# A change to a kernel

A Trainium2 kernel in raw Bass. Each change is traced through the code before it is run; then its result is given, and at the end why.

## The inputs

From the reference program:

~~~python
kernel_name = 'mk_vit_tower_d1_tok_img256_a38d9d'
~~~

The reference program's inputs, by name, type and shape:

~~~text
x: float32 [2, 1, 4096, 256]
L0_tok_d_gamma_batched: float32 [4096, 4096]
L0_tok_Wq: float32 [256, 256]
L0_tok_bq: float32 [256]
L0_tok_Wk: float32 [256, 256]
L0_tok_bk: float32 [256]
L0_tok_Wv: float32 [256, 256]
L0_tok_bv: float32 [256]
L0_tok_Wo: float32 [256, 256]
L0_tok_bo: float32 [256]
L0_tok_prelu_a: float32 []
L0_attn_gamma: float32 [256]
L0_attn_beta: float32 [256]
L0_attn_Wq: float32 [256, 256]
L0_attn_Wk: float32 [256, 256]
L0_attn_Wv: float32 [256, 256]
L0_attn_Wg: float32 [256, 256]
L0_attn_bg: float32 [256]
L0_attn_Wo: float32 [256, 256]
L0_attn_bo: float32 [256]
L0_ffn_attention_mask: float32 [8, 1, 1, 4096]
L0_ffn_wr: float32 [256, 1]
L0_ffn_br: float32 [1]
L0_ffn_w1: float32 [256, 1024]
L0_ffn_b1: float32 [1024]
L0_ffn_w2: float32 [1024, 256]
L0_ffn_b2: float32 [256]
~~~

## The kernel

This version passes the check below. Parts that the changes do not touch are left out, as marked.

~~~python
from contextlib import ExitStack
import concourse.bass as bass
from concourse import mybir
P = 128
CH = 512
TPC = CH // P
GT = 2
RG = 4
RP = 4
EPS = 1e-5
HEADS = 8
EXTRA = 3
# ... lines 13 to 22 left out
class Program:
    def __init__(self, nc, ctx, ins, out, batches, tokens, width, heads, hidden):
        self.nc, self.ctx, self.ins, self.out = nc, ctx, ins, out
        self.B, self.T, self.D, self.H, self.F = batches, tokens, width, heads, hidden
        self.KD = width // P
        self.NC = tokens // CH
# ... lines 29 to 33 left out
    def sem(self, name):
        if name not in self.used:
            self.used[name] = self.ctx.enter_context(self.nc.semaphore(name))
        return self.used[name]
def early(c, n):
    return isinstance(c, int) and c < n
def past(eng, sem, n):
    if not early(n, 1):
        eng.wait_ge(sem, n)
def sb(nc, ctx, name, shape, dt=F32):
    return ctx.enter_context(nc.sbuf_tensor(name, shape, dt))
def ps(nc, ctx, name, shape=(P, CH), dt=F32):
    return ctx.enter_context(nc.psum_tensor(name, list(shape), dt))
def setup_weights(pr, W, ident, work):
    nc, ins, KD, D = pr.nc, pr.ins, pr.KD, pr.D
    with ExitStack() as ctx:
# ... lines 50 to 56 left out
        (qk_loaded, vo_loaded, bq_ld, bk_ld, bv_ld, made, rows, prod, kept, hi_ok, lo_ok) = (
            pr.sem("w_" + n) for n in ("qk_loaded", "vo_loaded", "bq_ld", "bk_ld", "bv_ld", "consts", "rows", "products",
# ... lines 59 to 70 left out
        def _(pool):
# ... lines 72 to 78 left out
            for k in range(KD):
                nc.gpsimd.tensor_scalar(bq_rows[:, k, :], ones[:, :], wq_b[:, k, D:D + 1], None, ALU.mult).then_inc(rows, 1)
                nc.gpsimd.tensor_scalar(bv_rows[:, k, :], ones[:, :], bv1[:, k, 0:1], None, ALU.mult).then_inc(rows, 1)
# ... lines 82 to 117 left out
        def _(pe):
            pe.wait_ge(qk_loaded, 32)
            pe.wait_ge(bq_ld, 32)
            for j in range(KD):
                for k in range(KD):
                    mm = pe.matmul(pa[j][:, 0:D + 2], wkT[:, k, j * P:(j + 1) * P], wq_b[:, k, :], start=k == 0,
                                   stop=k == KD - 1)
                mm.then_inc(prod, 1)
            pe.wait_ge(bk_ld, 32)
            for j in range(KD):
                for k in range(KD):
                    mm = pe.matmul(pb[:, 2 * j:2 * j + 2], wq_b[:, k, j * P:(j + 1) * P], bk2[:, k, :],
                                   start=j == 0 and k == 0, stop=k == KD - 1, skip_group_check=True)
            mm.then_inc(prod, 1)
            pe.wait_ge(vo_loaded, 32)
            for j in range(KD):
                for k in range(KD):
                    mm = pe.matmul(pv[j][:, 0:D], wvT[:, k, j * P:(j + 1) * P], wo[:, k, :], start=k == 0, stop=k == KD - 1)
            mm.then_inc(prod, 1)
# ... lines 137 to 147 left out
def query_tiles(work, KD):
    return [work[:, (RP + i * KD) * CH:(RP + (i + 1) * KD) * CH].rearrange("p (k t) -> p k t", k=KD) for i in (1, 0)]
def tokenizer(pr, W, ident, scratch, work, value_bias):
    nc, ins, D, KD, NC, ST, NG = pr.nc, pr.ins, pr.D, pr.KD, pr.NC, pr.ST, pr.NG
    assert KD == 2 and NG % RG == 0 and NC % 2 == 0 and pr.B == 2 and RG * GT * CH == 2 * 2 * TPC * D
    PAIRS = NC // 2
    TURN_Y, RECTIFY, MOMENTS, NORM, SPLIT_X = 4, 5, 7, 10, 12
    TURN_MN, KEEP_MN = (max(n, ST * m // 16) for n, m in ((15, 10), (15, 12)))
    ROUTE = TURN_MN - 1
    with ExitStack() as ctx:
# ... lines 158 to 160 left out
        gate = sb(nc, ctx, "gate", [P, RG, GT, CH])
        p32 = work[:, 0:RP * CH].rearrange("p (i t) -> p i t", i=RP)
        h_sb = work[:, RP * CH:RP * CH + TPC * D].rearrange("p (j d) -> p j d", j=TPC)
        x32 = query_tiles(work, KD)
        x_hi, x_lo = W["x_hi"], W["x_lo"]
        p_hi, p_lo = (sb(nc, ctx, n, [P, 2, CH], F32R) for n in ("p_hi", "p_lo"))
        vf = sb(nc, ctx, "vf", [P, TPC, D + 2])
        yT = sb(nc, ctx, "yT", [P, KD, CH])
        mn_sb = sb(nc, ctx, "mn_sb", [P, TPC, D])
        mT_hi, mT_lo = (sb(nc, ctx, n, [P, KD, CH], F32R) for n in ("mT_hi", "mT_lo"))
# ... lines 171 to 176 left out
        S, Y, TR = pr.banks[0:2], pr.banks[2:4], pr.banks[4:8]
        KP, VP, G = S, [Y[0], Y[1], TR[0], TR[1]], [S[0], S[1], Y[0], Y[1]]
        pr.last_mnT = (mT_hi[:, :, :].bitcast(F32), mT_lo[:, :, :].bitcast(F32))
# ... lines 180 to 284 left out
        def _(act):
# ... lines 286 to 288 left out
            def keep_y(Q):
                past(act, y_turned, Q)
                act.wait_ge(ret_done, (Q + 1) * ST)
                for m in range(KD):
                    nc.scalar.activation(yT[:, m, :], Y[m][:, :], ACT.Identity,
                                         bias=W["bo_col"][:, m:m + 1]).then_inc(y_evac, 1)
# ... lines 295 to 299 left out
            for b in range(pr.B):
                def project(c, J, h):
# ... lines 302 to 311 left out
                    for m in range(KD):
                        act.wait_ge(k_evac, J * 2 + m + 1)
                        nc.scalar.activation(kt_hi[:, m, bass.ds(c * CH, CH)], p32[:, 2 * h + m, :],
# ... lines 315 to 319 left out
                def attend(c, M, h):
                    for i in range(ST):
                        if i == 1 and not early(c, 1):
                            keep_y(M - 1)
# ... lines 324 to 330 left out
                    if is_last(c):
                        if b < pr.B - 1:
                            split_x(0, 0, xp_ld[0], (b + 1) * PAIRS + 1, xp_hi)
                            keep_y(M)
                chunks(act, b, attend)
            def gram(c, h):
# ... lines 337 to 341 left out
                if early(c, 1):
                    keep_y(END - 1)
# ... lines 344 to 347 left out
        def _(dve):
# ... lines 349 to 352 left out
            def rectify(Q, part):
                for i in range(2):
                    if part == 0:
# ... lines 356 to 359 left out
                        nc.vector.tensor_scalar(mn_sb[:, 2 * i:2 * i + 2, :], TR[i][:, :], 0.0, W["prelu"][:, 0:1],
                                                ALU.min, ALU.mult).then_inc(neg_ok, 1)
                    else:
                        dve.wait_ge(neg_ok, Q * 2 + i + 1)
                        nc.vector.scalar_tensor_tensor(h_sb[:, 2 * i:2 * i + 2, :], TR[i][:, :], 0.0,
                                                       mn_sb[:, 2 * i:2 * i + 2, :], ALU.max, ALU.add).then_inc(h_ok, 1)
# ... lines 366 to 373 left out
            def norm(Q, part):
                dve.wait_ge(rstd_ok, Q + 1)
                for j in (2 * part, 2 * part + 1):
                    nc.vector.tensor_scalar(mn_sb[:, j, :], h_sb[:, j, :], mv[:, j, 0:1], rstd[:, j:j + 1],
                                            ALU.subtract, ALU.mult).then_inc(z_ok, 1)
            def route(Q, b, c, j):
# ... lines 380 to 383 left out
                nc.vector.tensor_tensor_reduce(out=h_wr[:, :], in0=h_sb[:, j, :], in1=W["wr"][:, :], scale=1.0, scalar=0.0,
                                               op0=ALU.mult, op1=ALU.add, accum_out=hw_now[:, j:j + 1]).then_inc(hw_ok, 1)
# ... lines 386 to 395 left out
            for b in range(pr.B):
                def project(c, J, h):
                    def low_k(m):
                        dve.wait_ge(k_hi_ok, J * 2 + m + 1)
                        nc.vector.tensor_tensor(kt_lo[:, m, bass.ds(c * CH, CH)], p32[:, 2 * h + m, :],
                                                kt_hi[:, m, bass.ds(c * CH, CH)].bitcast(F32),
# ... lines 402 to 406 left out
                    for j in range(TPC):
                        past(dve, v_lo_ok, J * TPC + j - 3)
                        dve.wait_ge(vp, J * TPC + j + 1)
                        nc.vector.tensor_tensor(vf[:, j, :], VP[j][:, 0:D + 2], W["v_bias"][:, :],
                                                ALU.add).then_inc(v_evac, 1)
# ... lines 412 to 419 left out
                def attend(c, M, h):
# ... lines 421 to 424 left out
                    for i in range(ST):
# ... lines 426 to 432 left out
                        nc.vector.scalar_tensor_tensor(p32[:, i % RP, :], S[i % 2][:, :], d_col[:, i:i + 1],
                                                       gate[:, g % RG, j, :], ALU.add, ALU.mult).then_inc(mul_done, 1)
# ... lines 435 to 471 left out
        def _(pool):
            nc.gpsimd.memset(power[:, :], -0.5).then_inc(power_ok, 1)
            def scale(Q):
                pool.wait_ge(mv_ok, (Q + 1) * TPC)
                pr.stand_alone(pool)
                nc.gpsimd.tensor_scalar(spread[:, :], mv[:, :, 1], 1.0 + EPS, EPS * EPS, ALU.mult,
                                        ALU.add).then_inc(spread_ok, 1)
# ... lines 479 to 482 left out
                for j in range(TPC):
                    nc.gpsimd.tensor_tensor(mn_sb[:, j, :], mn_sb[:, j, :], W["gamma"][:, :],
                                            ALU.mult).then_inc(scaled, 1)
                for j in range(TPC):
                    pool.wait_ge(scaled, Q * TPC + j + 1)
                    nc.gpsimd.tensor_tensor(mn_sb[:, j, :], mn_sb[:, j, :], W["beta"][:, :], ALU.add).then_inc(mn_ok, 1)
                for j in range(TPC):
                    nc.gpsimd.tensor_tensor(h_sb[:, j, :], h_sb[:, j, :], W["attn_bo"][:, :], ALU.add).then_inc(hb_ok, 1)
# ... lines 491 to 506 left out
        def _(pe):
# ... lines 508 to 525 left out
            for b in range(pr.B):
                def project(c, J, h):
                    pe.wait_ge(xp_lo, J + 1)
                    for m in range(KD):
# ... lines 530 to 532 left out
                        for k in range(KD):
                            for w, x in split_products(W["a_hi"][:, k, cols], W["a_lo"][:, k, cols],
                                                       x_hi[:, h, k, :], x_lo[:, h, k, :]):
                                n += 1
                                mm = pe.matmul(KP[m][:, :], w, x, start=n == 1, stop=n == 3 * KD)
                        mm.then_inc(kp, 1)
# ... lines 539 to 543 left out
                    for j in range(TPC):
# ... lines 545 to 547 left out
                        for k in range(KD):
                            for x, w in split_products(x_hi[:, h, k, rows], x_lo[:, h, k, rows],
                                                       W["vo_hi"][:, k, :], W["vo_lo"][:, k, :]):
                                n += 1
                                mm = pe.matmul(VP[j][:, 0:D + 2], x, w, start=n == 1, stop=n == 3 * KD)
                        mm.then_inc(vp, 1)
# ... lines 554 to 556 left out
                def retain(M, i):
# ... lines 558 to 560 left out
                    for m in range(KD):
                        cols = slice(m * P, (m + 1) * P)
                        for n, (v, p) in enumerate(split_products(v_hi[:, i, cols], v_lo[:, i, cols],
                                                                  p_hi[:, i % 2, :], p_lo[:, i % 2, :])):
                            mm = pe.matmul(Y[m][:, :], v, p, start=i == 0 and n == 0, stop=i == ST - 1 and n == 2)
                    mm.then_inc(ret_done, 1)
                def attend(c, M, h):
                    pe.wait_ge(xm_lo, M + 1)
                    for i in range(ST):
# ... lines 570 to 574 left out
                        for k in range(KD):
                            for w, x in split_products(kt_hi[:, k, rows], kt_lo[:, k, rows],
                                                       x_hi[:, h, k, :], x_lo[:, h, k, :]):
                                n += 1
                                mm = pe.matmul(S[i % 2][:, :], w, x, start=n == 1, stop=n == 3 * KD)
                        mm.then_inc(scores, 1)
# ... lines 581 to 596 left out
            def gram(c, h):
# ... lines 598 to 601 left out
                for j in range(TPC):
# ... lines 603 to 610 left out
                    for m in range(KD):
# ... lines 612 to 615 left out
                        mm = pe.matmul(G[2 + m][:, 0:D], high, g_lo[:, h, 1, tile], start=False, stop=False, skip_group_check=True)
                    if early(c, 1) and j == 0:
                        turn_y(END - 1)
                mm.then_inc(g_done, 1)
            gram_chunks(pe, gram)
def start_mix(pr, W2, heads_in, M, scratch, last_mnT):
    nc, ins, D, KD, END = pr.nc, pr.ins, pr.D, pr.KD, pr.B * pr.NC
# ... lines 623 to 645 left out
    def _(pool):
# ... lines 647 to 656 left out
        for k in range(KD):
            nc.gpsimd.tensor_tensor(heads_in["o_wr"][:, k, :], heads_in["o"][:, k, 0:D], W2["wr"][:, :], ALU.mult).then_inc(o_wr, 1)
        pool.wait_ge(pr.sem("hw_o_sum"), 2)
        nc.gpsimd.tensor_copy(heads_in["o"][:, :, D + 1:D + 2], heads_in["o"][:, :, D:D + 1]).then_inc(o_wr, 1)
        nc.gpsimd.tensor_scalar(W2["sum_wr"][:, :], W2["sum_wr"][:, :], -1.0, None, ALU.mult).then_inc(o_wr, 1)
# ... lines 662 to 669 left out
    def _(dve):
        nc.vector.tensor_reduce(W2["sum_wr"][:, :], W2["wr"][:, :], AX_X, ALU.add).then_inc(pr.sem("hw_o_sum"), 1)
        dve.wait_ge(o_wr, KD)
        nc.vector.tensor_reduce(heads_in["o"][:, :, D], heads_in["o_wr"][:, :, :], AX_X, ALU.add).then_inc(pr.sem("hw_o_sum"), 1)
# ... lines 674 to 686 left out
def values_and_gates(pr, pe, W2, M, c, h, j, gates_free=()):
# ... lines 688 to 690 left out
    for w, bank, sem, b in (("v", V[1], vv, 1), ("v", V[0], vv, 0), ("g", GB[0], gg, 0), ("g", GB[1], gg, 1)):
# ... lines 692 to 696 left out
        for k in range(pr.KD):
            for ww, x in split_products(W2[w + "_hi"][:, k, cols], W2[w + "_lo"][:, k, cols],
                                        M["m_hi"][:, h, b, k, :], M["m_lo"][:, h, b, k, :]):
                i += 1
                mm = pe.matmul(bank[:, :], ww, x, start=i == 1, stop=i == 3 * pr.KD)
        mm.then_inc(sem, 1)
def head_weights(pr, W2, heads_in, grams, banks, M):
    nc, D, KD, B = pr.nc, pr.D, pr.KD, pr.B
# ... lines 705 to 708 left out
    TP = [b[:, :].rearrange("p (m n) -> p m n", m=KD) for b in banks[0:3]]
# ... lines 710 to 714 left out
    def _(pe):
        pe.wait_ge(kept, 4)
        for i, (g0, c0, w) in enumerate(((0, 0, wk), (0, 0, wq), (0, D, wq), (0, D, wk), (2, 0, wk), (2, 0, wq))):
            if i >= 3:
                pe.wait_ge(prod_ok, i - 2)
            for m in range(KD):
                for k in range(KD):
                    mm = pe.matmul(TP[i % 3][:, m, :], grams[:, g0 + k, c0 + m * P:c0 + (m + 1) * P], w[:, k, :],
                                   start=m == 0 and k == 0, stop=k == KD - 1, skip_group_check=True)
            mm.then_inc(tp, 1)
        pe.wait_ge(made, 2 + P // head)
        for i, of in enumerate((0, 0, 1, 2, 3, 3)):
            pe.wait_ge(prod_ok, i + 1)
            for j in range(KD):
                for m in range(KD):
                    at = 4 * of + 2 * j
                    mm = pe.matmul(colp[:, at:at + 2], prod[:, i, m, j * P:(j + 1) * P], heads_in["ones"][:, :],
                                   start=i == 0 and j == 0 and m == 0, stop=m == KD - 1 and i not in (0, 4),
                                   skip_group_check=True)
        mm.then_inc(col_ok, 1)
# ... lines 735 to 738 left out
    def _(dve):
# ... lines 740 to 744 left out
        for i, w in enumerate((wq, wk, wk, wq, wq, wk)):
            dve.wait_ge(tp, i + 1)
            nc.vector.tensor_tensor(prod[:, i], TP[i % 3][:, :, :], w[:, :, :], ALU.mult).then_inc(prod_ok, 1)
# ... lines 748 to 752 left out
        nc.vector.tensor_tensor(top[:, :, :], att[:, :, 0, :], att[:, :, 1, :], ALU.max).then_inc(step, 1)
        dve.wait_ge(step, 2)
        for t in range(2):
            nc.vector.tensor_tensor(shifted[:, :, t, :], att[:, :, t, :], top[:, :, :], ALU.subtract).then_inc(step, 1)
        dve.wait_ge(exp_ok, 1)
        nc.vector.tensor_tensor(total[:, :, :], expd[:, :, 0, :], expd[:, :, 1, :], ALU.add).then_inc(step, 1)
        dve.wait_ge(step, 5)
        nc.vector.reciprocal(inv[:, :, :], total[:, :, :]).then_inc(step, 1)
        dve.wait_ge(step, 6)
        for t in range(2):
            nc.vector.tensor_tensor(W2["att"][:, :, t, :], expd[:, :, t, :], inv[:, :, :], ALU.mult).then_inc(step, 1)
        dve.wait_ge(step, 8)
    @block.scalar
    def _(act):
        act.wait_ge(step, 4)
        nc.scalar.activation(expd[:, :, :, :], shifted[:, :, :, :], ACT.Exp, scale=scale).then_inc(exp_ok, 1)
def mix(pr, W2, M, products, room, scratch, router, mlp_raw, W3, L):
    nc, ins, D, KD, NC = pr.nc, pr.ins, pr.D, pr.KD, pr.NC
    with ExitStack() as ctx:
        m_hi, m_lo = M["m_hi"], M["m_lo"]
        h_in, rows = (room[n] for n in ("h_in", "rows"))
        late = sb(nc, ctx, "late", [P, 8 * CH])
        base, stats, mv, spread, rstd1, w_raw, w_mid, power = (L[n] for n in (
            "base", "stats", "mv", "spread", "rstd_plus1", "w_raw", "w_mid", "power"))
        og_hi, og_lo = (sb(nc, ctx, n, [P, 2, 2, KD, CH], F32R) for n in ("og_hi", "og_lo"))
        t1, o32, g_sb, og32 = (late[:, i * 2 * CH:(i + 1) * 2 * CH].rearrange("p (i t) -> p i t", i=2)
                               for i in range(4))
        (vv, gg, t_ok, g_ok, o_ok, og_ok, ogh_ok, ogl_ok, op, h2_ok, st_ok, mv_ok, sp_ok, rs_ok, r1_ok, sh_ok,
         raw_ok, mid_ok, w_ok, w_kept, power_ok, raw_ld) = (pr.sem("mx_" + n) for n in (
            "vv", "gg", "t_ok", "g_ok", "o_ok", "og_ok", "ogh_ok", "ogl_ok", "op", "h2_ok", "st_ok", "mv_ok", "sp_ok",
            "rs_ok", "r1_ok", "sh_ok", "raw_ok", "mid_ok", "w_ok", "w_kept", "power_ok", "raw_ld"))
        base_ok = [pr.sem(f"mx_base_ok{s}") for s in range(2)]
        h_ld, m_ld = ([pr.sem(f"mx_{n}{h}") for h in range(2)] for n in ("h_ld", "m_ld"))
        st_x = [[pr.sem(f"mx_st_x{s}{h}") for h in range(2)] for s in range(2)]
        ffn_parts = [(x, slice(i * n, (i + 1) * n)) for x, n in (("w1", KD // 2), ("w2", pr.F // P // 2)) for i in range(2)]
        out_rows = pr.out.rearrange("b (c j p) d -> b c p j d", p=P, j=TPC)
        block = pr.block
        last = {}
        def rstd(h, s):
            return rows[:, h, s, :, D]
        def shift(h, s):
            return rows[:, h, s, :, D + 1]
        def chunks(step):
            for c in range(NC + 2):
                step(c, c % 2)
        def within(c, back=0):
            return 0 <= c - back < NC
        @block.sync
        def _(sp):
            def load_m(c, h):
                past(sp, gg, c * 4 - 4)
                for b in range(2):
                    for m, x in ((m_hi, "hi"), (m_lo, "lo")):
                        sp.dma_start(m[:, h, b].bitcast(F32), scratch["mT_" + x][b, c]).then_inc(m_ld[h], 16)
            def store(c, h, s):
# ... lines 808 to 810 left out
                sp.wait_ge(base_ok[s], (c + 1) * TPC)
                sp.dma_start(out_rows[s, c], base[:, h, s]).then_inc(st_x[s][h], 16)
            def step(c, h):
                if within(c, -1):
                    load_m(c + 1, 1 - h)
                if within(c):
                    past(sp, h2_ok, c * 4 - 4)
# ... lines 818 to 830 left out
        def _(act):
            def norm(c, h, s):
                past(act, st_x[s][h], c // 2 * 32)
                act.wait_ge(sh_ok, c * 2 + s + 1)
                for j in range(TPC):
                    nc.scalar.activation(base[:, h, s, j, :], rows[:, h, s, j, 0:D], ACT.Identity,
                                         bias=rows[:, h, s, j, D + 1:D + 2],
                                         scale=rstd1[:, h, s, j:j + 1]).then_inc(base_ok[s], 1)
            def blend(c, j):
# ... lines 840 to 842 left out
                past(act, o_ok, n)
# ... lines 844 to 847 left out
                for s in range(2):
                    act.wait_ge(gg, n + s + 1)
                    nc.scalar.activation(g_sb[:, s, :], GB[s][:, :], ACT.Sigmoid,
                                         bias=W2["bg_col"][:, j:j + 1]).then_inc(g_ok, 1)
# ... lines 852 to 879 left out
        def _(dve):
            def mixed(c, j):
                V, _ = mix_banks(M, c, j)
                for s in range(2):
                    n = c * 4 + 2 * j + s
                    past(dve, og_ok, n - 1)
                    dve.wait_ge(t_ok, n + 1)
                    nc.vector.scalar_tensor_tensor(o32[:, s, :], V[0][:, :], W2["att"][:, s, 0, j:j + 1], t1[:, s, :],
                                                   ALU.mult, ALU.add).then_inc(o_ok, 1)
            def low(c, h, j):
                for s in range(2):
                    dve.wait_ge(ogh_ok, c * 4 + 2 * j + s + 1)
                    nc.vector.tensor_tensor(og_lo[:, h, s, j, :], og32[:, s, :], og_hi[:, h, s, j, :].bitcast(F32),
                                            ALU.subtract).then_inc(ogl_ok, 1)
            def moments(c, h, s):
                n = c * 2 + s
                dve.wait_ge(h_ld[h], c // 2 * 32 + 32)
                past(dve, st_x[s][h], c // 2 * 32)
                for i in range(2):
                    dve.wait_ge(op, 2 * n + i + 1)
                    nc.vector.tensor_tensor(rows[:, h, s, 2 * i:2 * i + 2, 0:D], products[:, 2 * i:2 * i + 2, 0:D],
                                            h_in[:, h, s, 2 * i:2 * i + 2, :], ALU.add).then_inc(h2_ok, 1)
                nc.vector.tensor_tensor(w_raw[:, h, s, :], products[:, :, D], W2["h_router"][:, s, c * TPC:(c + 1) * TPC],
                                        ALU.add).then_inc(raw_ok, 1)
                for j in range(TPC):
                    dve.wait_ge(h2_ok, 2 * n + j // 2 + 1)
                    pr.stand_alone(dve)
                    nc.vector.bn_stats(stats[:, h, s, j, :], rows[:, h, s, j, 0:D]).then_inc(st_ok, 1)
                for j in range(TPC):
                    dve.wait_ge(st_ok, n * TPC + j + 1)
                    pr.stand_alone(dve)
                    nc.vector.bn_aggr(mv[:, h, s, j, :], stats[:, h, s, j, :]).then_inc(mv_ok, 1)
            def route(c, h, s):
                n = c * 2 + s
                dve.wait_ge(mv_ok, (n + 1) * TPC)
                dve.wait_ge(raw_ok, n + 1)
                nc.vector.scalar_tensor_tensor(w_mid[:, h, s, :], mv[:, h, s, :, 0], W2["sum_wr"][:, 0:1], w_raw[:, h, s, :],
                                               ALU.mult, ALU.add).then_inc(mid_ok, 1)
                dve.wait_ge(rs_ok, n + 1)
                dve.wait_ge(mid_ok, n + 1)
                nc.vector.tensor_tensor(rows[:, h, s, :, D + 2], w_mid[:, h, s, :], rstd(h, s), ALU.mult).then_inc(w_ok, 1)
                nc.vector.tensor_tensor(router[:, s, c * TPC:(c + 1) * TPC], w_mid[:, h, s, :], rstd(h, s),
                                        ALU.mult).then_inc(w_kept, 1)
# ... lines 923 to 948 left out
        def _(pool):
# ... lines 950 to 960 left out
            for q in range(STEPS):
                step = float(16 ** (STEPS - 1 - q))
                nc.gpsimd.memset(W3["step"][:, q, :], step).then_inc(made, 1)
                nc.gpsimd.tensor_scalar(W3["grid"][:, q], W3["index"][:, 1:PIV + 1].unsqueeze(2).to_broadcast([P, PIV, pr.ST]),
                                        step, None, ALU.mult).then_inc(made, 1)
            nc.gpsimd.tensor_copy(W3["column"][:, :], W3["index"][:, 0:pr.ST]).then_inc(made, 1)
            nc.gpsimd.tensor_copy(W3["row"][:, :], W3["index"][:, P:P + 1]).then_inc(made, 1)
            pool.wait_ge(made, 6 + 2 * STEPS)
            nc.gpsimd.tensor_scalar(W3["not_last"][:, :], W3["row"][:, :], float(P - 1), None, ALU.is_lt).then_inc(made, 1)
# ... lines 970 to 975 left out
            def gated(c, j):
                for s in range(2):
                    n = c * 4 + 2 * j + s
                    past(pool, ogl_ok, n - 1)
                    pool.wait_ge(o_ok, n + 1)
                    pool.wait_ge(g_ok, n + 1)
                    nc.gpsimd.tensor_tensor(og32[:, s, :], o32[:, s, :], g_sb[:, s, :], ALU.mult).then_inc(og_ok, 1)
            def scale(c, h, s):
# ... lines 984 to 986 left out
                nc.gpsimd.tensor_scalar(spread[:, h, s, :], mv[:, h, s, :, 1], EPS, None, ALU.add).then_inc(sp_ok, 1)
# ... lines 988 to 991 left out
                nc.gpsimd.tensor_tensor(shift(h, s), mv[:, h, s, :, 0], rstd(h, s), ALU.mult).then_inc(r1_ok, 1)
                nc.gpsimd.tensor_scalar(rstd1[:, h, s, :], rstd(h, s), 1.0, None, ALU.add)
                pool.wait_ge(r1_ok, n + 1)
                pr.stand_alone(pool)
                nc.gpsimd.tensor_scalar(shift(h, s), shift(h, s), -1.0, None, ALU.mult).then_inc(sh_ok, 1)
# ... lines 997 to 1002 left out
                    scale(c - 1, 1 - h, 0)
                if within(c):
                    gated(c, 1)
                if 2 <= c <= len(ffn_parts) + 1:
                    x, part = ffn_parts[c - 2]
                    pool.wait_ge(pr.sem("mw_hi"), c - 1)
                    nc.gpsimd.tensor_tensor(W3[x + "_lo"][:, part, :], mlp_raw[x][:, part, :],
                                            W3[x + "_hi"][:, part, :].bitcast(F32), ALU.subtract).then_inc(pr.sem("mw_lo"), 1)
                if c < 4:
                    spread_lanes(c)
            chunks(step)
            last["scale"] = lambda: scale(NC - 1, (NC - 1) % 2, 1)
        @block.tensor
        def _(pe):
            def project(c, h, s):
                n = c * 2 + s
                pe.wait_ge(ogl_ok, c * 4 + 3 + s)
                past(pe, h2_ok, n * 2)
                past(pe, raw_ok, n)
                for j in range(TPC):
                    tokens = slice(j * P, (j + 1) * P)
                    i = 0
                    for k in range(KD):
                        for x, w in split_products(og_hi[:, h, s, k, tokens], og_lo[:, h, s, k, tokens],
                                                   W2["o_hi"][:, k, :], W2["o_lo"][:, k, :]):
                            mm = pe.matmul(products[:, j, 0:D + 2], x, w, start=i == 0, stop=i == 3 * KD - 1)
                            i += 1
                    if j % 2 == 1:
                        mm.then_inc(op, 1)
            def step(c, h):
                if within(c) and c > 0:
                    pe.wait_ge(m_ld[h], c // 2 * 64 + 64)
                    if c == 1:
                        pe.wait_ge(o_ok, 2)
                        values_and_gates(pr, pe, W2, M, c, h, 0, (1, 2))
                    else:
                        pe.wait_ge(o_ok, c * 4)
# ... lines 1040 to 1042 left out
                if within(c) and c > 0:
                    pe.wait_ge(o_ok, c * 4 + 2)
# ... lines 1045 to 1050 left out
PIV = 15
ABOVE = 131072.0
class TopRows:
    TURNS = 2 * STEPS + 3
    def __init__(self, pr, W2, W3, router, sbuf, K):
        self.pr, self.W2, self.W3, self.router, self.K = pr, W2, W3, router, K
        ST = pr.ST
        Q = self.Q = pr.T // 2 // P
        self.w_br, self.key_f, self.low_f, self.scaled, self.full, self.no, self.place_f = (
            sbuf("top_" + n, [P, ST]) for n in ("w_br", "key", "low", "scaled", "full", "no", "place_f"))
# ... lines 1061 to 1067 left out
        self.of, self.cum, self.rank = (sbuf("top_" + n, [P, 2, ST]) for n in ("of", "cum", "rank"))
# ... lines 1069 to 1084 left out
    def dve_keys(self, b):
# ... lines 1086 to 1089 left out
        link(v.tensor_scalar(self.w_br[:, :], self.router[:, b, :], self.W2["br"][:, 0:1], None, ALU.add))
        bits = self.w_br[:, :].bitcast(I32)
# ... lines 1092 to 1101 left out
    def dve_count(self, q):
# ... lines 1103 to 1105 left out
        with self.pr.nc.allow_low_precision("counts up to 32"):
            v.tensor_reduce(self.counts[:, :], self.passed[:, :, :], AX_X, ALU.add).then_inc(self.counted, 1)
    def dve_advance(self, b, q):
# ... lines 1109 to 1111 left out
        link(v.scalar_tensor_tensor(self.reach[:, :], self.CB[b][:, 0:PIV], float(self.K), self.W3["step"][:, q % STEPS, :],
                                    ALU.is_ge, ALU.mult, accum_out=self.digit[:, 0:1]))
# ... lines 1114 to 1116 left out
        link(v.tensor_tensor(found[:, :], found[:, :], self.digit[:, :], ALU.add))
        if q == STEPS - 1:
            link(v.tensor_scalar(self.scaled[:, :], self.key_f[:, :], found[:, 0:1], ABOVE, ALU.subtract, ALU.mult))
            link(v.scalar_tensor_tensor(self.full[:, :], self.scaled[:, :], ABOVE, self.low_f[:, :], ALU.min, ALU.add))
            link(v.tensor_scalar(self.left[:, :], self.full[:, :], 0.0, 65535.0, ALU.max, ALU.min))
            self.dve_count(q + 1)
    def dve_ranks(self):
        v, link, ST = self.pr.nc.vector, self.link, self.pr.ST
        for i, op in enumerate((ALU.is_gt, ALU.is_equal)):
            link(v.tensor_scalar(self.of[:, i, :], self.full[:, :], self.low_found[:, 0:1], None, op))
        for i in range(2):
            link(v.tensor_tensor_scan(self.cum[:, i, :], self.zero[:, :], self.of[:, i, :], 0.0, ALU.add, ALU.add))
        with self.pr.nc.allow_low_precision("counts up to 32"):
            link(v.tensor_copy(self.of_b[:, 0:2 * ST], self.of[:, :, :]))
            link(v.tensor_copy(self.earlier_b[:, 2 * ST:2 * ST + 2], self.cum[:, 0, ST - 1:ST].to_broadcast([P, 2])))
            v.tensor_tensor(self.earlier_b[:, 0:2 * ST], self.cum[:, :, :], self.of[:, :, :], ALU.subtract).then_inc(self.counted, 1)
        link(v.tensor_tensor(self.no[:, :], self.of[:, 0, :], self.of[:, 1, :], ALU.add))
        link(v.tensor_scalar(self.no[:, :], self.no[:, :], -float(self.pr.T), float(self.pr.T), ALU.mult, ALU.add))
    def dve_places(self, b):
# ... lines 1136 to 1138 left out
        link(v.tensor_tensor(self.rank[:, 0, :], ties[:, 0:ST], self.of[:, 0, :], ALU.mult))
        link(v.scalar_tensor_tensor(self.rank[:, 1, :], ties[:, ST:2 * ST], self.n_above[:, 0:1], self.of[:, 1, :],
                                    ALU.add, ALU.mult))
        link(v.tensor_tensor(self.place_f[:, :], self.rank[:, 0, :], self.rank[:, 1, :], ALU.add))
        link(v.tensor_tensor(self.place[:, :], self.place_f[:, :], self.no[:, :], ALU.add))
# ... lines 1144 to 1150 left out
        columns = v.tensor_tensor(self.numbers[:, 0:Q, :], self.in_tile[:, :, :],
                                  self.W3["column"][:, :].unsqueeze(1).to_broadcast(shape), ALU.mult)
# ... lines 1153 to 1155 left out
        else:
            link(columns)
            link(v.tensor_scalar(self.numbers[:, Q:2 * Q, :], self.in_tile[:, :, :], self.W3["row"][:, 0:1], None, ALU.mult))
    def act_rows(self):
        nc, Q = self.pr.nc, self.Q
        nc.scalar.wait_ge(self.tiled, 1)
        nc.scalar.activation(self.numbers[:, Q:2 * Q, :], self.in_tile[:, :, :], ACT.Copy,
                             scale=self.W3["row"][:, 0:1]).then_inc(self.row_ok, 1)
# ... lines 1164 to 1169 left out
    def dve_list(self, b):
        v, Q = self.pr.nc.vector, self.Q
        v.wait_ge(self.summed, (b + 1) * self.TURNS)
        self.link(v.tensor_scalar(self.low_part[:, :], self.CB[b][:, Q:2 * Q], 1.0, float(b * self.pr.T), ALU.mult, ALU.add))
        v.scalar_tensor_tensor(self.rows[:, b, :], self.CB[b][:, 0:Q], float(P), self.low_part[:, :],
                               ALU.mult, ALU.add).then_inc(self.rows_ok, 1)
# ... lines 1176 to 1188 left out
    def pe_turn(self, b, i):
        pe, ST, ones, before = self.pr.nc.tensor, self.pr.ST, self.W3["ones"][:, :], self.W3["before"][:, :]
        pe.wait_ge(self.counted, b * self.TURNS + i + 1)
        if i < 2 * STEPS:
            mm = pe.matmul(self.CB[b][:, 0:PIV], ones, self.counts[:, :], start=True, stop=True)
        elif i == 2 * STEPS:
            pe.matmul(self.TIES[b][:, 0:2 * ST + 2], before, self.of_b[:, :], start=True, stop=False)
            mm = pe.matmul(self.TIES[b][:, 0:2 * ST + 2], ones, self.earlier_b[:, :], start=False, stop=True)
        else:
# ... lines 1198 to 1200 left out
            for t in range(part * ST // 2, (part + 1) * ST // 2):
                mm = pe.matmul(self.CB[b][:, 0:2 * self.Q], self.in_lane[:, :, t], self.numbers[:, :, t], start=t == 0,
                               stop=t == ST - 1)
        mm.then_inc(self.summed, 1)
def mlp(pr, W2, W3, ident, scratch, router, last_chunk):
    nc, ins, D, KD, ST, F, B = pr.nc, pr.ins, pr.D, pr.KD, pr.ST, pr.F, pr.B
    FT = F // P
    K = max(1, int(0.5 * pr.T))
    NU = pr.T // 2 // CH
    U = B * NU
    LAG, NORM, TURN, SPLIT, HELD = 2, 0, 4, 5, 3
    assert FT == 8 and NU == 4 and B == 2 and K == NU * CH
    with ExitStack() as ctx:
        top = TopRows(pr, W2, W3, router, lambda n, shape, dt=F32: sb(nc, ctx, n, shape, dt), K)
        taken, xn = sb(nc, ctx, "taken", [P, HELD, TPC, D + EXTRA]), sb(nc, ctx, "xn", [P, 2, TPC, D])
        x_hi, x_lo = (sb(nc, ctx, n, [P, 2, KD, CH], F32R) for n in ("fx_hi", "fx_lo"))
        a_hi, a_lo = (sb(nc, ctx, n, [P, 2, CH], F32R) for n in ("act_hi", "act_lo"))
        act32 = sb(nc, ctx, "act32", [P, 2, CH])
        y, b2 = sb(nc, ctx, "y", [P, TPC, D]), sb(nc, ctx, "b2", [P, 2, D])
        w_br = sb(nc, ctx, "w_row_br", [P, 2, TPC])
        out_sb = sb(nc, ctx, "out_sb", [P, 2, TPC, D])
        YB, HB, TR = pr.banks[0:2], pr.banks[4:6], pr.banks[6:8]
        (turned, hi_ok, lo_ok, h1, gelu_ok, ah_ok, al_ok, y_done, y_kept, xn_ok, base_ok, wb_ok, out_ok, b2_ld) = (
# ... lines 1224 to 1229 stand in the diff
        all_rows = scratch["rows"].rearrange("b c j p e -> (b c j p) e")
        up_to = [all_rows[0:(b + 1) * pr.T] for b in range(B)]
        out_rows = pr.out.rearrange("b t d -> (b t) d")
        def offsets(u, j):
            return bass.IndirectOffsetOnAxis(ap=top.rows[:, u // NU, (u % NU) * TPC + j:(u % NU) * TPC + j + 1], axis=0)
        def landed(u):
            return (u // HELD + 1) * 16
        def stored(eng, b):
            for h in range(2):
                eng.wait_ge(st_x[b][h], 16 * pr.NC)
        @block.sync
        def _(sp):
            for b in range(B):
                stored(sp, b)
            for i in range(2):
                sp.dma_start(b2[:, i, :], ins["ffn_b2"].partition_broadcast(P)).then_inc(b2_ld, 16)
        @block.gpsimd
        def _(pool):
            def gather(u):
# ... lines 1249 to 1251 left out
                past(pool, out_ok, (u - HELD + 1) * TPC)
                for j in range(TPC):
                    nc.gpsimd.indirect_dma_start(taken[:, u % HELD, j, :], None, up_to[u // NU], offsets(u, j)).then_inc(
                        x_ld[u % HELD][j], 16)
            def scatter(u):
                for j in range(TPC):
                    pool.wait_ge(out_ok, u * TPC + j + 1)
                    nc.gpsimd.indirect_dma_start(out_rows, offsets(u, j), out_sb[:, u % 2, j, :], None).then_inc(
                        st_out[u % 2], 16)
            def base(u):
                pool.wait_ge(xn_ok, (u + 1) * TPC)
                nc.gpsimd.tensor_tensor(taken[:, u % HELD, :, 0:D], taken[:, u % HELD, :, 0:D], xn[:, u % 2, :, :],
                                        ALU.add).then_inc(base_ok, 1)
            gather(0)
            last_chunk["scale"]()
            for u in range(1, HELD):
                gather(u)
            base(0)
            for u in range(U):
                if u + 1 < U:
                    base(u + 1)
                scatter(u)
                if u + HELD < U:
                    gather(u + HELD)
            for h in range(2):
                pool.wait_ge(st_out[h], U // 2 * TPC * 16)
        @block.scalar
        def _(act):
# ... lines 1280 to 1283 left out
            def norm(u, j):
                act.wait_ge(x_ld[u % HELD][j], landed(u))
                if j == 0:
                    past(act, turned, u - 1)
                    past(act, base_ok, u - 1)
                row = taken[:, u % HELD, j]
                nc.scalar.activation(xn[:, u % 2, j, :], row[:, 0:D], ACT.Identity, bias=row[:, D + 1:D + 2],
                                     scale=row[:, D:D + 1]).then_inc(xn_ok, 1)
# ... lines 1292 to 1298 left out
            for u in range(U):
                for j in range(FT):
                    act.wait_ge(h1, u * FT + j + 1)
                    past(act, al_ok, u * FT + j - 1)
                    nc.scalar.activation(act32[:, j % 2, :], HB[j % 2][:, :], ACT.Gelu_apprx_tanh,
                                         bias=W3["b1"][:, j:j + 1]).then_inc(gelu_ok, 1)
                    past(act, y_done, u * FT + j - 1)
                    act.wait_ge(gelu_ok, u * FT + j + 2)
                    nc.scalar.activation(a_hi[:, j % 2, :], act32[:, j % 2, :], ACT.Copy).then_inc(ah_ok, 1)
                    if NORM <= j < NORM + TPC and u + 1 < U:
                        norm(u + 1, j - NORM)
                    if j == SPLIT and u + 1 < U:
                        split(u + 1)
        @block.vector
        def _(dve):
            def split(u):
                for k in range(KD):
                    dve.wait_ge(hi_ok, u * KD + k + 1)
                    nc.vector.tensor_tensor(x_lo[:, u % 2, k, :], TR[k][:, :], x_hi[:, u % 2, k, :].bitcast(F32),
                                            ALU.subtract).then_inc(lo_ok, 1)
            def weigh(u):
                h = u % 2
                for j in range(TPC):
                    dve.wait_ge(x_ld[u % HELD][j], landed(u))
                nc.vector.tensor_scalar(w_br[:, h, :], taken[:, u % HELD, :, D + 2], W2["br"][:, 0:1], None, ALU.add).then_inc(wb_ok, 1)
                if u % NU == NU - 1:
# ... lines 1325 to 1330 stand in the diff
                for i in range(2):
                    nc.vector.tensor_tensor(y[:, 2 * i:2 * i + 2, :], YB[i][:, :], b2[:, :, :], ALU.add).then_inc(y_kept, 1)
            def give(u):
                h = u % 2
                past(dve, st_out[h], (u // 2) * TPC * 16)
                dve.wait_ge(wb_ok, u + 1 + (u + 1) // NU)
                dve.wait_ge(base_ok, u + 1)
                for j in range(TPC):
                    dve.wait_ge(y_kept, u * 2 + j // 2 + 1)
                    nc.vector.scalar_tensor_tensor(out_sb[:, h, j, :], y[:, j, :], w_br[:, h, j:j + 1],
                                                   taken[:, u % HELD, j, 0:D],
                                                   ALU.mult, ALU.add).then_inc(out_ok, 1)
            def search(g):
                n = g // 2
# ... lines 1345 to 1357 left out
            split(0)
            last_chunk["route"]()
            dve.wait_ge(pr.sem("mx_w_kept"), B * pr.NC)
            for u in range(U):
                for j in range(FT):
                    dve.wait_ge(ah_ok, u * FT + j + 1)
                    nc.vector.tensor_tensor(a_lo[:, j % 2, :], act32[:, j % 2, :], a_hi[:, j % 2, :].bitcast(F32),
                                            ALU.subtract).then_inc(al_ok, 1)
                    if j == 0 and u > 0:
                        if u == 1:
                            dve.wait_ge(b2_ld, 32)
                        keep_y(u - 1)
                    if j == 1 and u > 0:
# ... lines 1371 to 1381 stand in the diff
                past(pe, lo_ok, u * KD)
                for j in range(TPC):
                    pe.wait_ge(xn_ok, u * TPC + j + 1)
                    for k in range(KD):
                        t = pe.transpose(TR[k][:, j * P:(j + 1) * P], xn[:, u % 2, j, k * P:(k + 1) * P], ident[:, :])
                t.then_inc(turned, 1)
            def second(u, j):
                pe.wait_ge(al_ok, u * FT + j + 1)
                if j == 0:
                    past(pe, y_kept, u * 2)
                for t in range(TPC):
                    rows = slice(t * P, (t + 1) * P)
                    for n, (a, w) in enumerate(split_products(a_hi[:, j % 2, rows], a_lo[:, j % 2, rows],
                                                              W3["w2_hi"][:, j, :], W3["w2_lo"][:, j, :])):
# ... lines 1396 to 1401 stand in the diff
            turn(0)
            pe.wait_ge(pr.sem("mx_h2_ok"), 4 * pr.NC)
            pe.wait_ge(pr.sem("mx_raw_ok"), 2 * pr.NC)
            pe.wait_ge(pr.sem("mw_lo"), 4)
            for u in range(U):
                pe.wait_ge(hi_ok, (u + 1) * KD)
                for j in range(FT):
                    past(pe, gelu_ok, u * FT + j if u * FT + j > 1 else 0)
                    cols = slice(j * P, (j + 1) * P)
                    high = [(W3["w1_" + n][:, k, cols], x_hi[:, u % 2, k, :]) for k in range(KD) for n in ("hi", "lo")]
                    low = [(W3["w1_hi"][:, k, cols], x_lo[:, u % 2, k, :]) for k in range(KD)]
                    for n, (w, x) in enumerate(high + low):
                        if j == 0 and n == len(high):
                            pe.wait_ge(lo_ok, (u + 1) * KD)
                        mm = pe.matmul(HB[j % 2][:, :], w, x, start=n == 0, stop=n == 3 * KD - 1)
                    mm.then_inc(h1, 1)
# ... lines 1418 to 1420 left out
                    if u * FT + j == 4 * STEPS + 5:
# ... lines 1422 to 1425 left out
                    elif j == 0 and u > 0:
                        for back in range(LAG, 0, -1):
                            second(u - 1, FT - back)
                    if j == TURN and u + 1 < U:
                        turn(u + 1)
            for back in range(LAG, 0, -1):
                second(U - 1, FT - back)
def tokenizer_tables(pr, ctx):
    nc, KD, D = pr.nc, pr.KD, pr.D
    W = {n: sb(nc, ctx, n, [P, D]) for n in ("gamma", "beta", "attn_bo")}
    W["prelu"] = sb(nc, ctx, "prelu", [P, 1])
    W["bo_col"], W["bk_col"] = sb(nc, ctx, "bo_col", [P, KD]), sb(nc, ctx, "bk_col", [P, KD])
    W["kt"] = sb(nc, ctx, "kt", [P, 2, KD, pr.T], F32R)
    W["x_hi"], W["x_lo"] = (sb(nc, ctx, n, [P, 2, KD, CH], F32R) for n in ("x_hi", "x_lo"))
    W["v_bias"] = sb(nc, ctx, "v_bias", [P, D + 2])
    W["a_hi"], W["a_lo"] = (sb(nc, ctx, n, [P, KD, D], F32R) for n in ("a_hi", "a_lo"))
    W["vo_hi"], W["vo_lo"] = (sb(nc, ctx, n, [P, KD, D + 2], F32R) for n in ("vo_hi", "vo_lo"))
    return W
def build(nc, ins, out, batches, tokens, width, heads, hidden):
    KD, NC, FT = width // P, tokens // CH, hidden // P
    with ExitStack() as ctx:
        pr = Program(nc, ctx, ins, out, batches, tokens, width, heads, hidden)
        scratch = {n: nc.dram_tensor(f"scratch_{n}", (batches, NC, P) + s, F32, kind="Internal").ap() for n, s in (
            ("h", (TPC, width)), ("mn", (TPC, width)), ("mT_hi", (KD, CH)), ("mT_lo", (KD, CH)))}
        scratch["rows"] = nc.dram_tensor("scratch_rows", (batches, NC, TPC, P, width + EXTRA), F32, kind="Internal").ap()
        pr.block = ctx.enter_context(nc.Block())
        psum = ps(nc, ctx, "bank", (P, 8 * CH))
        banks = pr.banks = [psum[:, i * CH:(i + 1) * CH] for i in range(8)]
        ident = sb(nc, ctx, "ident", [P, P])
        work = sb(nc, ctx, "work", [P, 2 * KD * hidden])
        W2 = {"wr": sb(nc, ctx, "wr", [P, width]), "br": sb(nc, ctx, "br", [P, 1]), "sum_wr": sb(nc, ctx, "sum_wr", [P, 1]),
              "h_router": sb(nc, ctx, "h_router", [P, batches, pr.ST])}
        with ExitStack() as phase:
            W = tokenizer_tables(pr, phase)
            W["wr"], W["h_router"] = W2["wr"], W2["h_router"]
            value_bias = setup_weights(pr, W, ident, work)
            tokenizer(pr, W, ident, scratch, work, value_bias)
        router = sb(nc, ctx, "router", [P, batches, pr.ST])
        W3 = {"b1": sb(nc, ctx, "b1", [P, FT])}
        W3["grid"] = sb(nc, ctx, "grid", [P, STEPS, PIV, pr.ST], U16)
        W3["step"] = sb(nc, ctx, "step", [P, STEPS, PIV])
        W3["lanes"] = sb(nc, ctx, "lanes", [P, P, pr.ST], BF16)
        W3["ones"], W3["before"] = sb(nc, ctx, "ones", [P, P], BF16), sb(nc, ctx, "before", [P, P], BF16)
        W3["index"] = sb(nc, ctx, "index", [P, P + 1], I32)
        W3["column"] = sb(nc, ctx, "column", [P, pr.ST], BF16)
        W3["row"], W3["not_last"] = sb(nc, ctx, "row", [P, 1]), sb(nc, ctx, "not_last", [P, 1])
# ... lines 1472 to 1478 left out
        for i, x in enumerate(("w1_hi", "w1_lo", "w2_hi", "w2_lo")):
            W3[x] = ffn[:, i * n:(i + 1) * n].rearrange("p (k n) -> p k n", k=KD if i < 2 else FT)
        mlp_raw = {"w2": work[:, 0:n].rearrange("p (k n) -> p k n", k=FT),
                   "w1": work[:, n:2 * n].rearrange("p (k n) -> p k n", k=KD)}
        with ExitStack() as phase:
# ... lines 1484 to 1498 left out
            products = psum[:, 0:TPC * CH].rearrange("p (j n) -> p j n", j=TPC)
            last_chunk = mix(pr, W2, M, products, room, scratch, router, mlp_raw, W3, L)
        mlp(pr, W2, W3, ident, scratch, router, last_chunk)
def _layouts(inputs):
# ... lines 1503 to 1505 left out
    B, _, T, D = x.shape
    out = {
        "xT": x.reshape(B, T // CH, CH, D // P, P).transpose(0, 1, 4, 3, 2),
        "gateT": dg.reshape(T // CH, CH, T // P // GT, GT, P).transpose(0, 2, 4, 3, 1),
# ... lines 1510 to 1518 left out
    for n in ("br", "w1", "b1", "w2", "b2"):
# ... lines 1520 to 1524 left out
    arrays, (B, T, D, F) = _layouts(inputs)
# ... lines 1526 to 1532 left out
~~~

## The check

Each version is built for the chip and then run in the instruction-level simulator with its race detector on. The run must end, and the outputs must be finite and agree with the reference within bounds. A version can fail by a data race, a semaphore race, a deadlock, NaN or inf, wrong values, a read of memory that it has not written, or a refusal by the build. The simulator fills memory that was never written with NaN and refuses most reads of bytes that still belong to an earlier tile. The race detector takes semaphore waits and drains, with what follows from them, as order. Queue order serves between TensorE's matmuls and transposes, except in the row-tile case below; on another engine it does not order a compute instruction's write after an earlier compute instruction's read, whatever the distance. It also counts as data races, when nothing orders them, two engines on one PSUM bank and 32-partition quadrant, reads included; two matmuls from different row tiles of one tiling mode into one bank and quadrant; and two Pool instructions in which different Q7 cores both read or both write the same 16 partitions, the cores being counted from each operand's start partition. A wait on an engine's compute instruction covers its earlier compute instructions. Most reads of SBUF or PSUM bytes last written under another tensor's name are refused, padding included.

## Change 1, to the kernel above

~~~diff
--- before.py
+++ after.py
@@ -1224,6 +1224,7 @@
             pr.sem("ff_" + n) for n in ("turned", "hi_ok", "lo_ok", "h1", "gelu_ok", "ah_ok", "al_ok", "y_done", "y_kept",
                                         "xn_ok", "base_ok", "wb_ok", "out_ok", "b2_ld"))
         x_ld = [[pr.sem(f"ff_x_ld{h}{j}") for j in range(TPC)] for h in range(HELD)]
+        y_last, b2_ok = pr.sem("ff_y_last"), pr.sem("ff_b2_ok")
         st_out = [pr.sem(f"ff_st_out{h}") for h in range(2)]
         st_x = [[pr.sem(f"mx_st_x{s}{h}") for h in range(2)] for s in range(2)]
         block = pr.block
@@ -1325,6 +1326,12 @@
                     dve.wait_ge(wb_ok, u + 1 + u // NU)
                     nc.vector.tensor_tensor(w_br[:, h, TPC - 1:TPC], w_br[:, h, TPC - 1:TPC], W3["not_last"][:, :],
                                             ALU.mult).then_inc(wb_ok, 1)
+            def weigh_b2(j):
+                dve.wait_ge(base_ok, U)
+                dve.wait_ge(wb_ok, U + 2)
+                row = taken[:, (U - 1) % HELD, j, 0:D]
+                nc.vector.scalar_tensor_tensor(row, b2[:, 0, :], w_br[:, (U - 1) % 2, j:j + 1], row,
+                                               ALU.mult, ALU.add).then_inc(b2_ok, 1)
             def keep_y(u):
                 dve.wait_ge(y_done, (u + 1) * FT)
                 past(dve, out_ok, u * TPC)
@@ -1371,11 +1378,19 @@
                         give(u - 1)
                     if j == 3:
                         weigh(u)
+                    if u == U - 1 and 4 <= j:
+                        weigh_b2(j - 4)
                     search(u * FT + j)
                     if j == SPLIT and u + 1 < U:
                         split(u + 1)
-            keep_y(U - 1)
-            give(U - 1)
+            for i in range(TPC):
+                if i % 2 == 0:
+                    dve.wait_ge(y_last, i // 2 + 1)
+                j, h = i, (U - 1) % 2
+                dve.wait_ge(b2_ok, i + 1)
+                nc.vector.scalar_tensor_tensor(out_sb[:, h, j, :], YB[j // 2][:, (j % 2) * D:(j % 2 + 1) * D],
+                                               w_br[:, h, j:j + 1], taken[:, (U - 1) % HELD, j, 0:D],
+                                               ALU.mult, ALU.add).then_inc(out_ok, 1)
         @block.tensor
         def _(pe):
             def turn(u):
@@ -1396,6 +1411,10 @@
                         mm = pe.matmul(YB[t // 2][:, (t % 2) * D:(t % 2 + 1) * D], a, w,
                                        start=j == 0 and t % 2 == 0 and n == 0, stop=j == FT - 1 and n == 2,
                                        skip_group_check=True)
+                    if (u, j) == (U - 1, FT - 1) and t % 2 == 1:
+                        mm.then_inc(y_last, 1)
+                if (u, j) == (U - 1, FT - 1):
+                    return
                 mm.then_inc(y_done, 1)
             for i in range(top.TURNS):
                 top.pe_turn(0, i)
~~~

### Trace

1. The hunks in order.
   - Semaphores `y_last` and `b2_ok` are made.
   - `weigh_b2(j)` is added on VectorE. It reads `b2[:, 0, :]`, `w_br` and `taken`, writes the same `taken` row, and increments `b2_ok`.
   - In the VectorE loop, trips j = 4..7 of u = U-1 call `weigh_b2(j - 4)`. The final `keep_y(U - 1)` and `give(U - 1)` are replaced by a loop that reads `YB` in PSUM and writes `out_sb[:, h, j, :]`, incrementing `out_ok`.
   - In `second`, the last call increments `y_last` after t = 1 and t = 3, and returns before `mm.then_inc(y_done, 1)`.

2. Constants. The assert fixes FT = 8, NU = 4 and B = 2, so U = 8. HELD = 3 and TPC = 4; KD = 2 gives D = 256. For u = 7 the `taken` slot is 7 % 3 = 1 and the `out_sb` half is h = 1.

3. Does the missing `y_done` increment starve a waiter? The total is now 63 instead of 64. The remaining `keep_y(u)` calls run for u = 0..6 and wait at most for 7 * 8 = 56. ScalarE's `past(act, y_done, u * FT + j - 1)` peaks at 56 + 7 - 1 = 62. Both are met by 63. On `y_kept`, `keep_y(6)` brings it to 14, and `second(7, 0)` waits for `u * 2` = 14. No printed waiter needs more.

4. Can the waits of `weigh_b2` be met where they stand? `wb_ok` gets one increment per `weigh`, eight in all, and one extra at u = 3 and u = 7, so 10 = U + 2. `weigh(7)` is issued at j = 3, before the j = 4 call. `base_ok` = 8 needs `base(7)`, which Pool issues in its trip u = 6 after `scatter(5)`. `scatter(5)` needs `out_ok` 24, given by `give(5)` at VectorE's u = 6, j = 1. `xn_ok` = 32 comes from ScalarE's `norm(7, ·)` in u = 6, which waits for `turned` 6 and `base_ok` 6. None of these depends on the j = 4 trip of u = 7, so there is no cycle.

5. Is the in-place row of `taken` slot 1 safe? For unit 7, its earlier users in columns 0:D are the gather, ScalarE's `norm(7)` and Pool's `base(7)`. The `base_ok` wait covers `base(7)`, which itself waited for `xn_ok` 32, and each `norm` waited for its gather. A later gather into slot 1 would be u = 10, which does not exist. `b2` is loaded by two DMAs, and `b2_ld` 32 was waited for on VectorE at u = 1. All operands are SBUF with `w_br` a [P, 1] scalar, which VectorE takes.

6. Is the arithmetic kept? The old result was (YB + b2) * w + taken. The new one is YB * w + (b2 * w + taken). The `not_last` factor is already in `w_br[:, 1, 3]` by `wb_ok` 10. The values agree apart from rounding.

7. Is there a PSUM collision in the tail? In `second(7, 7)`, t = 0 and 1 write `YB[0]`, and t = 2 and 3 write `YB[1]`. `y_last` reaches 1 on the last matmul of t = 1; the Trainium skill's TensorE page states that matmuls complete in program order. VectorE then reads `YB[0]` while TensorE writes only `YB[1]`, another bank. `y_last` = 2 is waited for before i = 2. The slices `(j % 2) * D` match the matmul columns, and only one input comes from PSUM. This closes.

8. Which waits left with `give(U - 1)`? Its list is:
   - `past(dve, st_out[h], (u // 2) * TPC * 16)`
   - `dve.wait_ge(wb_ok, u + 1 + (u + 1) // NU)`
   - `dve.wait_ge(base_ok, u + 1)`
   - `dve.wait_ge(y_kept, ...)`

   For u = 7, the `wb_ok` value was 8 + 2 = 10 and the `base_ok` value 8; both now stand in `weigh_b2`. `y_kept` is replaced by `y_last`. The first was `st_out[1]` >= 3 * 4 * 16 = 192, and no added line carries it.

9. Does something else order it? The tail writes `out_sb[:, 1, j, :]`. The previous reader of that half is `scatter(5)`, four indirect DMAs whose increments take `st_out[1]` from 128 to 192.
   - `give(5)` waited for `st_out[1]` >= 2 * 64 = 128, which covers units 1 and 3 only.
   - `give(6)` waits for `st_out[0]` >= 192, which is units 0, 2 and 4 in the other half.

   Neither covers unit 5.

10. Could Pool's order stand in? VectorE waits for `base_ok` 8, and `base(7)` is issued on Pool after `scatter(5)`. That shows only that the DMAs were issued. The Trainium skill's DMA page gives the full completion semaphore as the ordering a kernel author has, and an instruction on the issuing queue is no substitute. In its code, Pool waits on `st_out` only at its end, `pool.wait_ge(st_out[h], U // 2 * TPC * 16)`, after everything. `gather(7)` is issued in Pool's trip u = 4, before `scatter(5)`, so its landing says nothing either. `scatter(6)` is another DMA, with no wait on `st_out` in the code in front of it.

11. Could a left-out line hold the wait? Lines 1345 to 1357 belong to `search` and to VectorE's code before `split(0)`, and lines 1249 to 1251 belong to `gather`, which runs for u = 7 before `scatter(5)` is issued. No printed line shows a wait for `st_out[1]` at 192 on VectorE or on any engine that VectorE later waits for. So `scatter(5)` reading `out_sb[:, 1, j, :]` and the tail's VectorE write to the same bytes stand unordered.

12. Remaining place: `out_ok` still ends at 32. `give(6)` ends at 28 and the tail adds four, so `scatter(7)` and Pool's last waits are met. The run would end.

13. Weighing. Counts, values, banks and the in-place update hold. In simulated time `scatter(5)` would probably land long before the tail, so values would likely stay right. A detector that takes only semaphore waits and drains, with what follows from them, as order has no path from the DMA's read to the write. The forecast is a data race on `out_sb[:, 1]` between the scatter of unit 5 and the new final `scalar_tensor_tensor`.

Verdict before the run: it fails with a data race (chance of passing: 6 in 100).

### Result

The version failed with a data race.

~~~text
RaceCondition: Single-core race (core 0)
WRITE(out_sb) without proper synchronization with prior op READ(out_sb) that updates ff_st_out1 to 144, but this WRITE only waited on ff_st_out1 >= 128. The prior op is SDMA packets on SWDGE queue 0 (qPoolDynamic) engines 0,1,2,3,4,5,6,7,8,9,10,11,12,13,14,15 (#52 on engine 0).
Prior Instruction I-17699 :  PL DMACopy out=[dt.float32@out_0_set:[[256, 8192], [1, 256]]] in=[dt.float32@out_sb_set+1024:[[2048, 128], [1, 256]], dt.int32@top_rows_set+20:[[32, 128], [1, 1]], R[Pool_last_index_17697]] queue=qPoolDynamic mode=Copy oob_is_err=True cce_op=AluOpType.bypass single_packet=False ant_dge_precooked=False  update:S[ff_st_out1]+=16
Current Instruction I-18909 : DVE TensorScalarPtr wait:S[ff_b2_ok]>=1 out=[dt.float32@out_sb_set+1024:[[2048, 128], [1, 256]]] in=[dt.float32@bank_set:[[4096, 128], [1, 256]], dt.float32@w_row_br_set+4:[[8, 128], [1, 1]], dt.float32@taken_set+1036:[[3108, 128], [1, 256]]] op0=AluOpType.mult reverse0=False op1=AluOpType.add reverse1=False apply_transpose=False is_tensor_scalar_addr=False is_scalar_tensor_tensor=True is_tensor_tensor_scan=False negate_second_output=False  update:S[ff_out_ok]++1
~~~

## Trying a fix

Steps 8 and 9 found this fault. The READ with `ff_st_out1` to 144 is the first DMA of `scatter(5)`; the tail's WRITE holds only the 128 from `give(5)`. The repair below restores 3 * 4 * 16 = 192 before the first tail write.

~~~diff
--- before.py
+++ after.py
@@ -1384,4 +1384,5 @@
                     if j == SPLIT and u + 1 < U:
                         split(u + 1)
+            dve.wait_ge(st_out[(U - 1) % 2], (U - 1) // 2 * TPC * 16)
             for i in range(TPC):
                 if i % 2 == 0:
~~~

The wait for 192 on `st_out[1]` covers units 1, 3 and 5, so all four reads of the old half precede the tail. It can be met: `scatter(5)` needs `out_ok` 24 from `give(5)`. The increments of `scatter(7)` follow the tail's writes and therefore the wait, so the count stays unambiguous. What remains is a second fault hidden behind the first; the bank order, `y_last` and the `taken` updates appear closed, so a pass is likely. Chance of passing: 93 in 100.

The patched version passed the check.

The run confirms that the single wait closes the race and that the check reports no further fault; the patched version was not run on a chip. The patch cures the fault and adds no more order than `give` had. The whole change stays: `weigh_b2`, `y_last` and the direct reads of `YB`. Nothing is given up beyond the unsafe overlap of the tail's writes with `scatter(5)`.

## Why change 1 failed

The deciding rule is on the Trainium skill's DMA page: the full completion semaphore is the order an author has with a DMA. In the passing kernel, `past(dve, st_out[h], (u // 2) * TPC * 16)` inside `give` protected this write. A chip has the same hazard: a late scatter would store unit 7's values in unit 5's rows. As that scatter is issued nearly two units earlier, it would likely have landed (not run).

The trace in hindsight. Steps 8 and 9 decided it and hold: the list of removed waits gave `st_out[1]` >= 192, and the waits that remain recount to 128 for half 1 and to 192 for half 0 alone. Step 10 rightly refused Pool's issue order. Step 11 rested partly on the left-out lines of `search` and `gather`; the first result shows that no wait in them ordered this pair. Step 13's remark that the scatter "would probably land long before the tail" is a guess about timing that neither result tests. Step 7's "This closes" and the counts 63, 62, 14 and 10 agree with the pass of the patched version.

To carry over. When a change replaces the last call of a helper with inline code, list every wait in that helper and, for each, find the same wait again, another order that implies it, or the reason why it is no longer needed. That includes the wait for the DMA that last read the double-buffered output half.
